# A change to a kernel

A Trainium2 kernel in raw Bass. Each change is traced through the code before it is run; then its result is given, and at the end why.

## The kernel

This version passes the check below. Parts that the changes do not touch are left out, as marked.

~~~python
from contextlib import ExitStack
import concourse.bass as bass
from concourse import mybir
ALU = mybir.AluOpType
ACT = mybir.ActivationFunctionType
AX = mybir.AxisListType
F32 = mybir.dt.float32
F16 = mybir.dt.float16
U32 = mybir.dt.uint32
P = 128
HEADS = 16
DH = 64
EPS = 1e-5
FOLD_BITS = 7
XN_BITS = 8
PROB_BITS = 14
WF_BITS = 12
FLOOR = 1e-15
def flamingo_layer(nc, x, ctx_in, g_xattn, g_ffn, wq, wk, wv, wo, bo, ffn_w, ffn_b, logits, u, out):
    B, SQ, D = x.shape
    _, J, CD = ctx_in.shape
    ID = HEADS * DH
    HJ = HEADS * J
    NOPS = ffn_w.shape[0]
    KT = D // P
    CT = CD // P
    HP = ID // P
    BJ = B * J
    NQ = SQ // P
    NC = -(-HJ // P)
    PW = 2 * J
    CORE = DH
    REST = J - CORE
    MAIN = HEADS * CORE // P
    BODY = (NC - 1) * P
    TAIL = HJ - BODY
    TH = TAIL // 2
# ... lines 38 to 40 left out
    FOURS = HP // 2
    assert BODY == (MAIN + 1) * P and TAIL % 2 == 0 and TAIL + TH <= P
    HB = 512 // J
    BANKS = [(h, min(h + HB, HEADS)) for h in range(0, HEADS, HB)]
    NT = B * NQ
    RING = 2 * B
# ... lines 47 to 53 stand in the diff
        def sb(name, shape, dt=F32):
            return stack.enter_context(nc.sbuf_tensor(name, shape, dt))
        def sem(name):
            return stack.enter_context(nc.semaphore(name))
        class Carve:
            def __init__(self, base):
                self.base, self.at = base, 0
            def take(self, words):
                self.at += words
                return self.base[:, self.at - words:self.at]
        A_WORDS = B * HJ
        fold_area = sb("fold_area", [P, KT * A_WORDS])
# ... lines 66 to 69 left out
        c.at = A_WORDS
# ... lines 71 to 73 left out
        c.at = 2 * A_WORDS
# ... lines 75 to 77 left out
        c.at = 3 * A_WORDS
# ... lines 79 to 87 left out
        def at(start, words):
            return work[:, start:start + words]
        xr = at(0, RING * D).rearrange("p (r n) -> p r n", r=RING)
        vT = at(D, HP * BJ).rearrange("p (h n) -> p h n", h=HP)
        c = Carve(work)
        c.at = RING * D
# ... lines 94 to 96 left out
        room_b = c.take(D)
# ... lines 98 to 103 left out
        wf_split = c.take(PRODUCTS * D).bitcast(F16).rearrange("p (m s k n) -> p m s k n", m=PRODUCTS, s=2, k=2)
        x2T_at = c.at
        x2T = c.take(PRODUCTS * HD).bitcast(F16)
        x2s = c.take(D).bitcast(F16)
        room_a = c.take(D)
        room_c = c.take(HD)
        bias = c.take(D)
        assert c.at == 16592
# ... lines 112 to 117 stand in the diff
        c = Carve(work)
        c.at = folds
        kT = c.take(HP * BJ).rearrange("p (h n) -> p h n", h=HP)
        wqT = c.take(HP * D).rearrange("p (h n) -> p h n", h=HP)
        k_stage = [c.take(2 * BJ).rearrange("p (e n) -> p e n", e=2),
                   at(D + HP * BJ, 2 * BJ).rearrange("p (e n) -> p e n", e=2)]
        assert c.at <= x2T_at and D + HP * BJ + 2 * BJ <= RING * D
        free = x2T_at + KT * D
# ... lines 126 to 137 left out
        scale_v, scale_q, scale_f, back_o = red[:, 44:45], red[:, 45:46], red[:, 46:47], red[:, 47:48]
# ... lines 139 to 142 left out
        exp_scale, o_scale, f_scale = cst[:, 0:1], cst[:, 1:2], cst[:, 2:3]
# ... lines 144 to 151 left out
        banks = stack.enter_context(nc.psum_tensor("banks", [P, 8, 512], F32))
# ... lines 153 to 175 left out
        v_staged, v_stage_hi, v_stage_lo = sem("v_staged"), sem("v_stage_hi"), sem("v_stage_lo")
        k_staged, k_stage_hi, k_stage_lo = sem("k_staged"), sem("k_stage_hi"), sem("k_stage_lo")
        pick_step, idx_ready, gate_ready = sem("pick_step"), sem("idx_ready"), sem("gate_ready")
        exp_scale_ready, o_scale_ready, f_scale_ready, bias_ready = (
            sem("exp_scale_ready"), sem("o_scale_ready"), sem("f_scale_ready"), sem("bias_ready"))
        bo_loaded, bo_parts, bo_ready, bo_set = sem("bo_loaded"), sem("bo_parts"), sem("bo_ready"), sem("bo_set")
        wf_again, wf_summed = sem("wf_again"), sem("wf_summed")
        x_loaded = [sem(f"x_loaded{r}") for r in range(RING)]
        turn_due = sem("turn_due")
        out_stored = [sem(f"out_stored{r}") for r in range(RING)]
        x_stats, x_var, ve1_ready, x_rstd, xn_ready = (
            sem("x_stats"), sem("x_var"), sem("ve1_ready"), sem("x_rstd"), sem("xn_ready"))
        x_hi, x_lo, xT_turned = sem("x_hi"), sem("x_lo"), sem("xT_turned")
        s_done, mx_ready, nmx_ready, exp_done = sem("s_done"), sem("mx_ready"), sem("nmx_ready"), sem("exp_done")
        rsum_ready, p_ready, p_hi, p_lo, pT_turned, pad_zeroed = (
            sem("rsum_ready"), sem("p_ready"), sem("p_hi"), sem("p_lo"), sem("pT_turned"), sem("pad_zeroed"))
# ... lines 192 to 199 stand in the diff
        def valid(o):
            return not isinstance(o, int) or 0 <= o < NT // RING
        def nth(o, m, per=1):
            return o * (RING * per) + m * per
        def nth_pair(o, m, per=1):
            return o * (RING // 2 * per) + m // 2 * per
        def number(o, m):
            return o * RING + m if isinstance(o, int) else None
        def is_tile(o, m, *n):
            return number(o, m) in n
        def positive(o, m, back):
# ... lines 211 to 218 stand in the diff
        def group_place(g):
            start = 2 * g * 2 * HD
            count = 1 if g == 3 else 2
            return x2T[:, start:start + count * 2 * HD].rearrange("p (s j k n) -> p s j k n", s=2, j=count, k=2)
        def group_stage(g):
            return x2s[:, 0:2 * (HD if g == 3 else D)].rearrange("p (s n) -> p s n", s=2)
# ... lines 225 to 237 stand in the diff
        def xT_place(o, m):
            return xT_second if is_tile(o, m, 1) else xT
        PIECES = [(0, 2), (2, 3)]
        EARLY = BANKS[1][1] * CORE // P
        def turned_early(o, m):
            return is_tile(o, m, 0, NT - 1)
        def heads_of(piece):
            return BANKS[piece[0]][0], BANKS[piece[1] - 1][1]
# ... lines 246 to 260 left out
        ROUND = [0, 4, 6, 2]
# ... lines 262 to 265 left out
        PROJECT, REMAINDER, VALUE, SPREAD, TURN, KEY, PASS = range(7)
# ... lines 267 to 279 left out
        def visited_last(place):
            last = place - len(ROUND)
# ... lines 282 to 301 left out
        def pair_of_heads(k, s, h):
            four, a = h // 2, h % 2
            cols = a_split[k][:, s, :, 4 * four * J:4 * (four + 1) * J].rearrange("p b (e r j) -> p e b r j", e=2, r=2)
# ... lines 305 to 316 left out
        def low(lo, value, scale, hi):
            return nc.vector.scalar_tensor_tensor(out=lo, in0=value, scalar=scale, in1=hi, op0=ALU.mult, op1=ALU.subtract)
        @block.sync
        def _(sp):
            for b in range(B):
                sp.dma_start(ctx_raw[:, b, :], ctx_in[b, :, :]).then_inc(ctx_loaded[b], 16)
            for n, (h0, h1) in enumerate(V_PIECES):
                cols = slice(h0 * P, h1 * P)
# ... lines 325 to 328 left out
            for n in range(4):
                rows = slice(n * HP // 4, (n + 1) * HP // 4)
                sp.dma_start(wo_raw[:, rows, :], wo.rearrange("(h p) n -> p h n", p=P)[:, rows, :]).then_inc(wo_loaded[n], 16)
            for n in range(2):
                cols = slice(n * ID // 2, (n + 1) * ID // 2)
# ... lines 334 to 337 left out
            for n in range(2):
                rows = slice(n * KT // 2, (n + 1) * KT // 2)
                sp.dma_start(wq_raw[:, rows, :], wq.rearrange("(k p) n -> p k n", p=P)[:, rows, :]).then_inc(wq_loaded[n], 16)
            sp.dma_start(xr[:, 0, :], x[0, 0:P, :]).then_inc(x_loaded[0], 16)
            def due(semaphore, count):
                sp.wait_ge(semaphore, count)
                sp.sem_inc(turn_due, 1)
# ... lines 345 to 350 left out
            def load_x(ol, ml):
# ... lines 352 to 355 left out
                batch, rows = rows_of(ol, ml)
# ... lines 357 to 372 left out
            sp.dma_start(xr[:, 1, :], x[1, 0:P, :]).then_inc(x_loaded[1], 16)
# ... lines 374 to 377 left out
            sp.dma_start(wf_raw, ffn_w[bass.ds(op, 1), :, :].rearrange("o (k p) n -> p (o k) n", p=P)).then_inc(wf_again, 16)
            sp.wait_ge(k_stage_lo, key_staged_before(UNITS))
            turn_x(0, 1)
# ... lines 381 to 392 stand in the diff
                        if positive(*pair, 2):
                            due(f_done, nth_pair(*pair, PRODUCTS))
                        turn_group(2)
                    for lag in (2, 3):
                        ol, ml = tile(o, m, lag)
                        if valid(ol):
# ... lines 399 to 404 stand in the diff
                else:
                    pair = tile(o, m, -3)
                    if valid(pair[0]) and paired(*pair):
                        due(x2_lo, nth_pair(*pair, GROUPS) + 1)
# ... lines 409 to 416 stand in the diff
                        due(x2_lo, nth_pair(*pair, GROUPS) + 2)
# ... lines 418 to 425 stand in the diff
                    if not positive(o, m, 1):
                        sp.wait_ge(pad_zeroed, 2)
                    elif not early:
                        due(o_done, nth(o, m))
                    if is_tile(o, m, 1):
                        sp.dma_start(bias, ffn_b[bass.ds(op, 1), :].to_broadcast([P, D])).then_inc(bias_loaded, 16)
                    if early:
                        for s, half_ready in enumerate((p_hi, p_lo)):
                            due(half_ready, nth(o, m, 4) + 2)
                            sp.dma_start_transpose(turned[:, s * NC:s * NC + EARLY, :],
                                                   ps[:, s * LOW:s * LOW + EARLY * P]).then_inc(pT_parts[s], 16)
                    due(p_tail, nth(o, m) + 1)
                    if early:
                        sp.dma_start_transpose(turned[:, EARLY:NC, :], ps[:, EARLY * P:LOW]).then_inc(pT_parts[2], 16)
                    due(p_lo, nth(o, m, 4) + 4)
# ... lines 441 to 468 stand in the diff
            pool.wait_ge(ident_zero, 1)
            nc.gpsimd.affine_select(out=ident, in_=ident, compare_op=ALU.not_equal, fill=1.0, base=0,
                                    pattern=[[-1, P]], channel_multiplier=1).then_inc(ident_ready, 1)
# ... lines 472 to 478 left out
            def x_scale(q1, b1):
                pool.wait_ge(x_var, nth(q1, b1) + 1)
                nc.gpsimd.tensor_tensor(ve1, mv1[:, 1:2], eps, ALU.add).then_inc(ve1_ready, 1)
                nc.gpsimd.tensor_tensor(nmean1, mv1[:, 0:1], neg_one, ALU.mult).then_inc(ve1_ready, 1)
# ... lines 483 to 487 left out
            def side_split(t):
# ... lines 489 to 493 left out
                for n, at in enumerate((P + TAIL, 3 * P + TAIL)):
                    half = slice(P + n * TH, P + (n + 1) * TH)
# ... lines 496 to 541 left out
            def step(o, m):
                on, mn = tile(o, m, 2)
                o2, m2 = tile(o, m, -2)
# ... lines 545 to 549 left out
                if valid(o2):
                    pool.wait_ge(x2n_ready, nth(o2, m2) + 1)
                if valid(o2) and m % 2 == 1 and paired(o2, m2):
                    pair = nth_pair(o2, m2, GROUPS)
                    left, right = slice(0, HD), slice(HD, D)
                    if positive(o2, m2, 2):
                        pool.wait_ge(x2_lo, pair)
                    nc.gpsimd.tensor_tensor(room_c, room_b[:, left], room_b[:, right], ALU.add).then_inc(x2_summed, 1)
                    pool.wait_ge(x2_summed, pair + 1)
                    nc.gpsimd.tensor_tensor(room_b[:, left], room_a[:, left], room_b[:, left], ALU.subtract).then_inc(x2_summed, 1)
                    pool.wait_ge(x2_summed, pair + 2)
                    pool.wait_ge(x2_lo, pair + 1)
                    nc.gpsimd.tensor_tensor(room_a[:, left], room_c, room_a[:, left], ALU.subtract).then_inc(x2_summed, 1)
                    pool.wait_ge(x2_summed, pair + 3)
                    nc.gpsimd.tensor_tensor(room_a[:, right], room_a[:, right], room_a[:, left], ALU.subtract).then_inc(x2_summed, 1)
                if valid(o2):
# ... lines 566 to 572 stand in the diff
                if is_tile(o, m, 0):
                    weights_summed()
            steps(pool, step)
        @block.scalar
        def _(act):
            for b in range(B):
                act.wait_ge(ctxT_done, b + 1)
                nc.scalar.copy(ctxT[:, :, b * J:(b + 1) * J],
                               banks[:, b, 0:CT * J].rearrange("p (k n) -> p k n", k=CT)).then_inc(ctxT_copied, 1)
# ... lines 582 to 613 left out
            def side_copied(t):
# ... lines 615 to 619 left out
                for e in range(2):
                    place = side_stage[t % 2].rearrange("p b (i e m) -> p b i e m", i=FOURS, e=2)[:, :, :, e, :]
# ... lines 622 to 678 left out
            def probs_high(o, m, n):
# ... lines 680 to 689 left out
                nc.scalar.activation(by_core(ps[:, h0 * CORE:h1 * CORE]), values[:, :, 0:CORE], ACT.Copy,
                                     scale=2.0 ** PROB_BITS).then_inc(p_hi, 1)
                nc.scalar.activation(by_rest(ps[:, MAIN * P + h0 * REST:MAIN * P + h1 * REST]), values[:, :, CORE:J], ACT.Copy,
                                     scale=2.0 ** PROB_BITS).then_inc(p_hi, 1)
            def group_high(g, value):
                nc.scalar.activation(group_stage(g)[:, 0, :], value, ACT.Copy, scale=2.0 ** XN_BITS).then_inc(x2_hi, 1)
            def group_high_of(o, m, g):
                if positive(o, m, 2) or g > 0:
                    act.wait_ge(x2T_turned, nth_pair(o, m, 16 * GROUPS) + 16 * g)
                if g == 0:
                    act.wait_ge(x2n_ready, nth(o, m) + 1)
                    if is_tile(o, m, 0):
                        act.wait_ge(wf_lo, PRODUCTS)
                    group_high(0, room_a)
                elif g == 1:
                    act.wait_ge(x2n_ready, nth(o, m) + 2)
                    act.wait_ge(x2_summed, nth_pair(o, m, GROUPS) + 2)
                    group_high(1, room_b)
                elif g == 2:
                    act.wait_ge(x2_summed, nth_pair(o, m, GROUPS) + 4)
                    group_high(2, room_a)
# ... lines 711 to 721 stand in the diff
                act.wait_ge(scale_f_ready, 1)
                act.wait_ge(wf_again, 16)
                for i in places:
                    if i == 4:
                        act.wait_ge(wf_summed, 4)
                    part = (b11, b21, t2, b12, t1, t4, b22)[i]
                    nc.scalar.activation(wf_split[:, i, 0], part, ACT.Copy, scale=scale_f).then_inc(wf_hi, 1)
            def step(o, m):
# ... lines 730 to 742 stand in the diff
                if is_tile(o, m, 2):
                    act.wait_ge(bias_loaded, 16)
# ... lines 745 to 753 stand in the diff
                    probs_high(o, m, 1)
                    act.wait_ge(p_hi, nth(o, m, 4) + 4)
                    nc.scalar.copy(ps.rearrange("p (s n) -> p s n", s=2)[:, :, HJ:HJ + TH],
                                   ps[:, BODY:HJ].rearrange("p (s n) -> p s n", s=2)).then_inc(p_tail, 1)
                if is_tile(o, m, 0):
# ... lines 759 to 766 stand in the diff
            draw_logits, shifted_logits = pick[0:1, 0:8], pick[0:1, 16:24]
            dve.wait_ge(small_loaded, 32)
            nc.vector.reduce_max(pick[0:1, 34:35], draw_logits, AX.X).then_inc(pick_step, 1)
            dve.wait_ge(pick_step, 1)
            nc.vector.tensor_scalar(shifted_logits, draw_logits, pick[0:1, 34:35], None, ALU.subtract).then_inc(pick_step, 1)
            dve.wait_ge(pick_step, 6)
            nc.vector.tensor_scalar(pick[0:1, 56:64], shifted_logits, pick[0:1, 33:34], None, ALU.subtract).then_inc(pick_step, 1)
            dve.wait_ge(pick_step, 7)
            nc.vector.tensor_tensor(pick[0:1, 64:72], pick[0:1, 56:64], pick[0:1, 48:56], ALU.subtract).then_inc(pick_step, 1)
# ... lines 776 to 932 left out
            def probs_low(o, m, n):
# ... lines 934 to 937 left out
                cols = slice(h0 * CORE, h1 * CORE)
                low(by_core(lo[:, cols]), values[:, :, 0:CORE], 2.0 ** PROB_BITS, by_core(hi[:, cols])).then_inc(p_lo, 1)
                cols = slice(MAIN * P + h0 * REST, MAIN * P + h1 * REST)
                low(by_rest(lo[:, cols]), values[:, :, CORE:J], 2.0 ** PROB_BITS, by_rest(hi[:, cols])).then_inc(p_lo, 1)
            def attention_sum(o, m):
                dve.wait_ge(o_done, nth(o, m) + 1)
                if not positive(o, m, 1):
                    dve.wait_ge(o_scale_ready, 2)
                nc.vector.scalar_tensor_tensor(out=xr[:, m, :], in0=o_ps, scalar=o_scale, in1=xr[:, m, :],
                                               op0=ALU.mult, op1=ALU.add).then_inc(x2_ready, 1)
                dve.wait_ge(x2_ready, nth(o, m) + 1)
                nc.vector.bn_stats(bn2, xr[:, m, :]).then_inc(x2_stats, 1)
            def x2_variance(o, m):
                nc.vector.bn_aggr(mv2, bn2).then_inc(x2_var, 1)
            def x2_normalized(o, m):
# ... lines 953 to 960 stand in the diff
            def group_low(g, value):
                low(group_stage(g)[:, 1, :], value, 2.0 ** XN_BITS, group_stage(g)[:, 0, :]).then_inc(x2_lo, 1)
            def group_low_of(o, m, g):
# ... lines 964 to 971 stand in the diff
                tile_half = (0, 0, 1, 1, 1, 1, 0)[i]
                cols = (slice(0, HD), slice(0, HD), slice(0, HD), slice(HD, D), slice(HD, D), slice(0, HD), slice(HD, D))[i]
                half = xr[:, m + tile_half, cols]
                dve.wait_ge(f_done, nth_pair(o, m, PRODUCTS) + done)
                if i == 0:
                    dve.wait_ge(x2b_ready, nth(o, m) + 2)
                    if not positive(o, m, 2):
                        dve.wait_ge(f_scale_ready, 1)
                if i in (1, 5):
                    dve.wait_ge(f_added, nth_pair(o, m, PRODUCTS) + i + (0 if i == 1 else -2))
# ... lines 982 to 992 stand in the diff
                t1, t2, t4 = wf_sum
                for n, i in enumerate(places):
                    part = (b11, b21, t2, b12, t1, t4, b22)[i]
# ... lines 996 to 1002 stand in the diff
                op, mp = tile(o, m, -1)
                o2, m2 = tile(o, m, -2)
                ended = tile(o, m, -6)
                pair = tile(o, m, -4 if even else -3)
                begun = tile(o, m, -4 if even else -5)
                grouped = valid(pair[0]) and paired(*pair)
                multiplied = valid(begun[0]) and paired(*begun)
                if even and valid(ended[0]) and paired(*ended):
                    added(*ended, 6)
                if not even and multiplied:
                    added(*begun, 2)
                    added(*begun, 3)
                if valid(o2):
                    dve.wait_ge(x2_stats, nth(o2, m2) + 1)
                if is_tile(o, m, 0):
                    x_low(o1, m1)
                if valid(o):
# ... lines 1020 to 1027 stand in the diff
                    maxima(o, m, 1)
                if valid(o2):
                    x2_normalized(o2, m2)
                if valid(o):
                    maxima(o, m, 2)
                if valid(o1) and not is_tile(o, m, 0):
# ... lines 1034 to 1038 left out
                if multiplied:
                    added(*begun, 0 if even else 4)
                    added(*begun, 1 if even else 5)
                if valid(o):
# ... lines 1043 to 1050 stand in the diff
                    dve.wait_ge(x_stats, nth(on, mn) + 1)
                if valid(o):
                    softmax(o, m, 1)
                if valid(on):
                    x_variance()
# ... lines 1056 to 1070 stand in the diff
            def split_products(ps, lhs, rhs, first, last, onto=False):
                for n, (l, r) in enumerate(((0, 0), (0, 1), (1, 0))):
                    mm = nc.tensor.matmul(ps, lhs(l), rhs(r), start=first and n == 0, stop=last and n == 2, skip_group_check=onto)
                return mm
            def spread(m, bank, at=0):
                pe.wait_ge(amax_ready[m], 1)
                nc.tensor.transpose(banks[:, bank, at:at + P], amax[:, m:m + 1].to_broadcast([P, P]), ident).then_inc(amax_spread[m], 1)
# ... lines 1078 to 1082 left out
            for b in range(B):
                pe.wait_ge(ctx_loaded[b], 16)
                for k in range(CT):
                    mm = nc.tensor.transpose(banks[:, b, k * J:(k + 1) * J], ctx_raw[:, b, k * P:(k + 1) * P], ident[0:J, 0:J])
# ... lines 1087 to 1089 left out
            for h in range(HP):
# ... lines 1091 to 1093 left out
                for k in range(CT):
                    mm = nc.tensor.matmul(banks[:, h, 0:BJ], wv_raw[:, k, h * P:(h + 1) * P], ctxT[:, k, :],
                                          start=k == 0, stop=k == CT - 1)
                mm.then_inc(v_done, 1)
            def keys_of(h):
                if h % (HP // 2) == 0:
                    pe.wait_ge(wk_loaded[h // (HP // 2)], 16)
                for k in range(CT):
                    mm = nc.tensor.matmul(banks[:, pair_of(PROJECT, h // 2) + h % 2, 0:BJ], wk_raw[:, k, h * P:(h + 1) * P], ctxT[:, k, :],
                                          start=k == 0, stop=k == CT - 1)
                mm.then_inc(k_done, 1)
            def query_turned(n):
# ... lines 1106 to 1108 left out
                for h in (2 * n, 2 * n + 1):
                    for k in range(KT):
                        mm = nc.tensor.transpose(banks[:, pair_of(TURN, n) + h % 2, k * P:(k + 1) * P],
                                                 wq_raw[:, k, h * P:(h + 1) * P], ident)
                    mm.then_inc(wqT_done, 1)
            def taken_before(place):
                last = visited_last(place)
# ... lines 1116 to 1205 left out
            def scores(o, m):
                pe.wait_ge(xT_turned, nth(o, m, 16) + 16)
                turned = xT_place(o, m)
                for n, (h0, h1) in enumerate(BANKS):
# ... lines 1210 to 1217 left out
                    for k in LAST_FOLDED:
                        if is_tile(o, m, 0) and k == LAST_FOLDED[-1]:
                            heads_folded(n)
                        mm = split_products(s_bank(m, n), lambda s: turned[:, s, k, :],
                                            lambda s: a_split[k][:, s, m % B, h0 * J:h1 * J], k == LAST_FOLDED[0], k == LAST_FOLDED[-1])
                    mm.then_inc(s_done, 1)
            def attention(o, m):
                b, turned, early = m % B, probs_place(o, m), turned_early(o, m)
                turns = 16 if is_tile(o, m, 0) else 32
                if early:
                    pe.wait_ge(pT_parts[0], turns)
                else:
                    pe.wait_ge(pT_turned, nth(o, m, 16) + 16)
                if positive(o, m, 1):
                    pe.wait_ge(x2_ready, nth(o, m))
                else:
                    all_folded()
                    pe.wait_ge(vw_lo, highs_after(VALUES - 1))
                    pe.wait_ge(v_stage_lo, len(STAGED_VALUES))
                    pe.wait_ge(side_turned, 16 * KT)
                    pe.wait_ge(bo_set, 16 * 2 * B)
                def values_of(s, ch):
                    return vw[:, b, s, ch, :] if ch < MAIN else vw_side[:, :, b, 2 * s, :]
                if early:
                    for ch in range(EARLY):
                        for s in range(2):
                            nc.tensor.matmul(o_ps, turned[:, ch, :], values_of(s, ch), start=(ch, s) == (0, 0), stop=False)
                    pe.wait_ge(pT_parts[1], turns)
                    for ch in range(EARLY):
                        nc.tensor.matmul(o_ps, turned[:, NC + ch, :], values_of(0, ch), start=False, stop=False)
                    pe.wait_ge(pT_parts[2], turns)
                    for ch in range(EARLY, NC - 1):
                        for s in range(2):
                            nc.tensor.matmul(o_ps, turned[:, ch, :], values_of(s, ch), start=False, stop=False)
                    pe.wait_ge(pT_turned, nth(o, m, 16) + 16)
                    for ch in range(EARLY, NC - 1):
                        nc.tensor.matmul(o_ps, turned[:, NC + ch, :], values_of(0, ch), start=False, stop=False)
                else:
                    for ch in range(NC - 1):
                        split_products(o_ps, lambda s: turned[:, s * NC + ch, :], lambda s: values_of(s, ch), ch == 0, False)
                rows = TAIL + TH + 1
                for s in range(2):
                    mm = nc.tensor.matmul(o_ps, turned[0:rows, s * NC + NC - 1, :], vw_side[0:rows, :, b, 2 * s + 1, :],
                                          start=False, stop=s == 1)
                mm.then_inc(o_done, 1)
            def product(o, m, i):
                pair = nth_pair(o, m, PRODUCTS)
                place = (chain, side_sum, chain, cross, chain, cross, chain)[i]
                start = i in (0, 1, 3)
                if i == 0:
                    if not positive(o, m, 2):
                        pe.wait_ge(wf_lo, PRODUCTS)
                    else:
                        pe.wait_ge(f_added, pair)
                    pe.wait_ge(x2T_turned, nth_pair(o, m, 16 * GROUPS) + 16)
                if i == 2:
                    pe.wait_ge(x2T_turned, nth_pair(o, m, 16 * GROUPS) + 48)
                if i == 4:
                    pe.wait_ge(x2T_turned, nth_pair(o, m, 16 * GROUPS) + 64)
                if i in (2, 4, 5, 6):
                    pe.wait_ge(f_added, pair + {2: 1, 4: 3, 5: 4, 6: 5}[i])
                x2 = operand(i)
                for k in range(2):
# ... lines 1281 to 1306 stand in the diff
                multiplied = valid(begun[0]) and paired(*begun)
                if valid(o):
                    scores(o, m)
                if multiplied:
                    product(*begun, 0 if even else 4)
# ... lines 1312 to 1329 stand in the diff
def kernel(**inputs):
    import numpy as np
    import concourse.bacc as bacc
# ... lines 1333 to 1345 left out
~~~

## The check

Each version is built for the chip and then run in the instruction-level simulator with its race detector on. The run must end, and the outputs must be finite and agree with the reference within bounds. A version can fail by a data race, a semaphore race, a deadlock, NaN or inf, wrong values, a read of memory that it has not written, or a refusal by the build. The simulator fills memory that was never written with NaN and refuses most reads of bytes that still belong to an earlier tile. The race detector takes semaphore waits and drains, with what follows from them, as order. Queue order serves between TensorE's matmuls and transposes, except in the row-tile case below; on another engine it does not order a compute instruction's write after an earlier compute instruction's read, whatever the distance. It also counts as data races, when nothing orders them, two engines on one PSUM bank and 32-partition quadrant, reads included; two matmuls from different row tiles of one tiling mode into one bank and quadrant; and two Pool instructions in which different Q7 cores both read or both write the same 16 partitions, the cores being counted from each operand's start partition. A wait on an engine's compute instruction covers its earlier compute instructions. Most reads of SBUF or PSUM bytes last written under another tensor's name are refused, padding included.

## Change 1, to the kernel above

~~~diff
--- before.py
+++ after.py
@@ -47,7 +47,7 @@
     FIRST = 6
     LOOPS = (NT - 2 - FIRST) // RING
     HD = D // 2
-    PAIRS = NT // 2 - 2
+    PAIRS = NT // 2 - 1
     PRODUCTS = 7
     assert B == 4 and D == 512 and len(BANKS) == 3 and (NT - 2 - FIRST) % RING == 0
     with ExitStack() as stack:
@@ -112,6 +112,12 @@
         ident = bias[:, 0:P]
         xT_second = xr[:, RING - 1, :].bitcast(F16).rearrange("p (s k n) -> p s k n", s=2, k=KT)
         pT_last = fold_area[:, 0:KEYS // 2].bitcast(F16).rearrange("p (c n) -> p c n", n=P)
+        c = Carve(fold_area)
+        c.at = A_WORDS
+        lone_stage = [c.take(D).bitcast(F16).rearrange("p (s n) -> p s n", s=2) for _ in range(2)]
+        lone_turned = [c.take(D).bitcast(F16).rearrange("p (s j k n) -> p s j k n", s=2, j=2, k=2) for _ in range(2)]
+        corner_raw = c.take(D).rearrange("p (k n) -> p k n", k=2)
+        corner_split = c.take(D).bitcast(F16).rearrange("p (s k n) -> p s k n", s=2, k=2)
         wf_raw = at(x2T_at, KT * D).rearrange("p (k n) -> p k n", k=KT)
         wf_quarter = [[wf_raw[:, 2 * r:2 * r + 2, n * HD:(n + 1) * HD] for n in range(2)] for r in range(2)]
         wf_sum = [room.rearrange("p (k n) -> p k n", k=2) for room in (xr[:, RING - 2, :], xr[:, RING - 1, :], room_b)]
@@ -192,8 +198,11 @@
         p_tail, pT_parts = sem("p_tail"), [sem(f"pT_part{i}") for i in range(3)]
         o_done, x2_ready, x2_stats, x2_var, ve2_ready, x2_rstd, x2n_ready, x2b_ready = (
             sem("o_done"), sem("x2_ready"), sem("x2_stats"), sem("x2_var"), sem("ve2_ready"), sem("x2_rstd"), sem("x2n_ready"), sem("x2b_ready"))
-        x2_summed, x2_hi, x2_lo, x2T_turned, x2T_high = sem("x2_summed"), sem("x2_hi"), sem("x2_lo"), sem("x2T_turned"), sem("x2T_high")
+        x2_summed, x2_hi, x2_lo, x2T_turned = sem("x2_summed"), sem("x2_hi"), sem("x2_lo"), sem("x2T_turned")
         f_done, f_added, out_ready = sem("f_done"), sem("f_added"), sem("out_ready")
+        x2_lone_hi, x2_lone_lo, f_lone = sem("x2_lone_hi"), sem("x2_lone_lo"), sem("f_lone")
+        x2T_high, x2T_low = ([sem(f"{w}{n}") for n in range(2)] for w in ("x2T_high", "x2T_low"))
+        corner_loaded, corner_hi, corner_lo = sem("corner_loaded"), sem("corner_hi"), sem("corner_lo")
         block = stack.enter_context(nc.Block())
         def tile(o, m, lag):
             return o + (m + lag) // RING, (m + lag) % RING
@@ -211,8 +220,6 @@
             return not isinstance(o, int) or o * RING + m - back >= 0
         def paired(o, m):
             return not isinstance(o, int) or 0 <= o * RING + m < 2 * PAIRS
-        def alone(o, m):
-            return isinstance(o, int) and 2 * PAIRS <= o * RING + m < NT
         def rows_of(o, m):
             return m % B, bass.ds((o * 2 + m // B) * P, P)
         GROUPS = 4
@@ -225,13 +232,8 @@
         def operand(i):
             g, j = ((0, 0), (0, 1), (2, 0), (1, 0), (3, 0), (1, 1), (2, 1))[i]
             return group_place(g)[:, :, j]
-        LONE = {2 * PAIRS: (0, 6), 2 * PAIRS + 1: (1, 7), 2 * PAIRS + 2: (2, 5), 2 * PAIRS + 3: (0, 0)}
-        def lone_place(n):
-            return group_place(LONE[n][0])
-        def lone_bank(n):
-            return banks[:, LONE[n][1], :]
-        def groups_before(n):
-            return GROUPS * PAIRS + n - 2 * PAIRS
+        def lone_bank(n, half):
+            return banks[:, 2 * (n - 2 * PAIRS) + half, 0:HD]
         AS_LOADED, AS_SUMMED = (0, 1, 6), (4, 3, 2, 5)
         def xn_place(o, m):
             return room_b if is_tile(o, m, 0, 1) else xn_late
@@ -381,12 +383,9 @@
             def step(o, m):
                 o1, m1 = tile(o, m, 1)
                 if m % 2 == 0:
-                    ended, ended_next = tile(o, m, -6), tile(o, m, -5)
-                    if valid(ended[0]) and paired(*ended):
-                        sp.wait_ge(f_added, nth_pair(*ended, PRODUCTS) + PRODUCTS)
-                        for tile_done in (ended, ended_next):
-                            batch, rows = rows_of(*tile_done)
-                            sp.dma_start(out[batch, rows, :], xr[:, tile_done[1], :]).then_inc(out_stored[tile_done[1]], 16)
+                    ended = tile(o, m, -6)
+                    if valid(ended[0]) and paired(*ended) and not is_tile(o, m, NT):
+                        store_pair(*ended)
                     pair = tile(o, m, -4)
                     if valid(pair[0]) and paired(*pair):
                         due(x2_lo, nth_pair(*pair, GROUPS) + 3)
@@ -399,6 +398,8 @@
                             load_x(ol, ml)
                     if valid(o1) and not is_tile(o, m, 0):
                         turn_x(o1, m1)
+                    if is_tile(o, m, NT):
+                        turn_lone(NT - 2)
                     if valid(pair[0]) and paired(*pair):
                         due(x2_lo, nth_pair(*pair, GROUPS) + 4)
                         turn_group(3)
@@ -409,8 +410,6 @@
                         if positive(*pair, 2):
                             due(f_done, nth_pair(*pair, PRODUCTS) - PRODUCTS + 2)
                         turn_group(0)
-                    if is_tile(*pair, 2 * PAIRS):
-                        turn_lone(2 * PAIRS)
                     if valid(o1):
                         turn_x(o1, m1)
                     if valid(pair[0]) and paired(*pair):
@@ -418,8 +417,9 @@
                         if positive(*pair, 2):
                             due(f_done, nth_pair(*pair, PRODUCTS) - PRODUCTS + 6)
                         turn_group(1)
-                    if is_tile(*pair, 2 * PAIRS):
-                        turn_lone(2 * PAIRS + 1)
+                if is_tile(o, m, NT - 1):
+                    sp.wait_ge(s_done, len(BANKS) * NT)
+                    sp.dma_start(corner_raw, ffn_w[bass.ds(op, 1), 0:HD, HD:D].rearrange("o (k p) n -> p (o k) n", p=P)).then_inc(corner_loaded, 16)
                 if valid(o):
                     turned = probs_place(o, m)
                     early = turned_early(o, m)
@@ -441,28 +441,37 @@
                     start = NC + EARLY if early else 0
                     sp.dma_start_transpose(turned[:, start:, :], ps[:, start * P:]).then_inc(pT_turned, 16)
                 if is_tile(o, m, NT):
-                    turn_lone(NT - 2)
+                    store_pair(*tile(o, m, -6))
                 if is_tile(o, m, NT + 1):
                     turn_lone(NT - 1)
-                    store_lone(2 * PAIRS)
-                    store_lone(2 * PAIRS + 1)
+                    store_pair(*tile(o, m, -5))
                     store_lone(NT - 2)
                     store_lone(NT - 1)
+            def store_pair(o, m):
+                sp.wait_ge(f_added, nth_pair(o, m, PRODUCTS) + PRODUCTS)
+                for half in range(2):
+                    batch, rows = rows_of(o, m + half)
+                    sp.dma_start(out[batch, rows, :], xr[:, m + half, :]).then_inc(out_stored[m + half], 16)
             def turn_lone(n):
-                place, stage = lone_place(n), group_stage(0)
-                due(x2_hi, groups_before(n) + 1)
-                due(f_done, PRODUCTS * (PAIRS - 1) + {0: 2, 1: 6, 2: PRODUCTS, 3: PRODUCTS + 1}[n - 2 * PAIRS])
-                sp.dma_start_transpose(place[:, 0].rearrange("p j k n -> p (j k) n"), stage[:, 0, :]).then_inc(x2T_high, 16)
-                due(x2_lo, groups_before(n) + 1)
-                sp.dma_start_transpose(place[:, 1].rearrange("p j k n -> p (j k) n"), stage[:, 1, :]).then_inc(x2T_turned, 16)
+                place, stage = lone_turned[n - 2 * PAIRS], lone_stage[n - 2 * PAIRS]
+                due(x2_lone_hi, n - 2 * PAIRS + 1)
+                sp.dma_start_transpose(place[:, 0].rearrange("p j k n -> p (j k) n"), stage[:, 0, :]).then_inc(x2T_high[n - 2 * PAIRS], 16)
+                due(x2_lone_lo, n - 2 * PAIRS + 1)
+                sp.dma_start_transpose(place[:, 1].rearrange("p j k n -> p (j k) n"), stage[:, 1, :]).then_inc(x2T_low[n - 2 * PAIRS], 16)
             def store_lone(n):
                 o, m = tile(0, 0, n)
                 batch, rows = rows_of(o, m)
-                sp.wait_ge(out_ready, n - 2 * PAIRS + 1)
-                sp.dma_start(out[batch, rows, :], xr[:, m, :]).then_inc(out_stored[m], 16)
+                if n == NT - 1:
+                    for half in range(2):
+                        cols = slice(half * HD, (half + 1) * HD)
+                        sp.wait_ge(out_ready, 2 * (n - 2 * PAIRS) + half + 1)
+                        sp.dma_start(out[batch, rows, cols], xr[:, m, cols]).then_inc(out_stored[m], 16)
+                else:
+                    sp.wait_ge(out_ready, 2 * (n - 2 * PAIRS) + 2)
+                    sp.dma_start(out[batch, rows, :], xr[:, m, :]).then_inc(out_stored[m], 16)
             steps(sp, step)
             for r in range(RING):
-                sp.wait_ge(out_stored[r], 16 * (NT // RING))
+                sp.wait_ge(out_stored[r], 16 * (NT // RING) + (16 if r == (NT - 1) % RING else 0))
         @block.gpsimd
         def _(pool):
             nc.gpsimd.memset(ident, 0.0).then_inc(ident_zero, 1)
@@ -566,7 +575,7 @@
                     if is_tile(o2, m2, 0):
                         pool.wait_ge(bias_ready, 1)
                     if is_tile(o2, m2, NT - 2, NT - 1):
-                        pool.wait_ge(x2_lo, groups_before(number(o2, m2)) + 1)
+                        pool.wait_ge(x2_lone_lo, number(o2, m2) - 2 * PAIRS + 1)
                     nc.gpsimd.tensor_tensor(xr[:, m2, :], xr[:, m2, :], bias, ALU.add).then_inc(x2b_ready, 1)
                 if valid(on):
                     x_scale(on, mn)
@@ -711,11 +720,12 @@
                 else:
                     group_high(3, room_c)
             def lone_high(n):
-                act.wait_ge(x2T_turned, 16 * groups_before(n))
-                if n > 2 * PAIRS:
-                    act.wait_ge(x2T_high, 16 * (n - 2 * PAIRS))
                 act.wait_ge(x2n_ready, n + 1)
-                group_high(0, room_b if n % 2 else room_a)
+                nc.scalar.activation(lone_stage[n - 2 * PAIRS][:, 0, :], room_b if n % 2 else room_a, ACT.Copy,
+                                     scale=2.0 ** XN_BITS).then_inc(x2_lone_hi, 1)
+            def corner_high():
+                act.wait_ge(corner_loaded, 16)
+                nc.scalar.activation(corner_split[:, 0], corner_raw, ACT.Copy, scale=scale_f).then_inc(corner_hi, 1)
             def weights_high(places):
                 (b11, b12), (b21, b22) = wf_quarter
                 t1, t2, t4 = wf_sum
@@ -730,13 +740,13 @@
                 o1, m1 = tile(o, m, 1)
                 pair = tile(o, m, -4 if m % 2 == 0 else -3)
                 grouped = valid(pair[0]) and paired(*pair)
+                if is_tile(o, m, NT + 1):
+                    lone_high(NT - 1)
                 if valid(o1):
                     x_normalized(o1, m1)
                     x_high(o1, m1)
                 if grouped:
                     group_high_of(*pair, 2 if m % 2 == 0 else 0)
-                if m % 2 == 1 and is_tile(*pair, 2 * PAIRS):
-                    lone_high(2 * PAIRS)
                 if valid(o):
                     exponentials(o, m, 0)
                     exponentials(o, m, 1)
@@ -745,9 +755,10 @@
                     act.wait_ge(gate_ready, 1)
                     nc.scalar.activation(bias, bias, ACT.Copy, scale=gates[:, 1:2]).then_inc(bias_ready, 1)
                 if grouped:
+                    if is_tile(o, m, NT):
+                        corner_high()
+                        lone_high(NT - 2)
                     group_high_of(*pair, 3 if m % 2 == 0 else 1)
-                if m % 2 == 1 and is_tile(*pair, 2 * PAIRS):
-                    lone_high(2 * PAIRS + 1)
                 if valid(o):
                     exponentials(o, m, 2)
                     probs_high(o, m, 0)
@@ -759,8 +770,6 @@
                     weights_high(AS_LOADED)
                 if is_tile(o, m, 1):
                     weights_high(AS_SUMMED)
-                if is_tile(o, m, NT, NT + 1):
-                    lone_high(number(o, m) - 2)
             steps(act, step)
         @block.vector
         def _(dve):
@@ -953,8 +962,6 @@
                 dve.wait_ge(x2_rstd, nth(o, m) + 1)
                 if m % 2 == 1 and not positive(o, m, 2):
                     dve.wait_ge(wf_lo, PRODUCTS)
-                elif is_tile(o, m, NT - 2, NT - 1):
-                    dve.wait_ge(x2_lo, groups_before(number(o, m) - 2) + 1)
                 elif positive(o, m, 2):
                     dve.wait_ge(x2_lo, nth_pair(o, m, GROUPS) - (1 if m % 2 == 0 else 2))
                 nc.vector.tensor_scalar(room_b if m % 2 else room_a, xr[:, m, :], mv2[:, 0:1], rstd2, ALU.subtract, ALU.mult).then_inc(x2n_ready, 1)
@@ -964,8 +971,13 @@
                 dve.wait_ge(x2_hi, nth_pair(o, m, GROUPS) + g + 1)
                 group_low(g, (room_a, room_b, room_a, room_c)[g])
             def lone_low(n):
-                dve.wait_ge(x2_hi, groups_before(n) + 1)
-                group_low(0, room_b if n % 2 else room_a)
+                dve.wait_ge(x2_lone_hi, n - 2 * PAIRS + 1)
+                low(lone_stage[n - 2 * PAIRS][:, 1, :], room_b if n % 2 else room_a, 2.0 ** XN_BITS,
+                    lone_stage[n - 2 * PAIRS][:, 0, :]).then_inc(x2_lone_lo, 1)
+            def corner_low():
+                dve.wait_ge(corner_hi, 1)
+                nc.vector.scalar_tensor_tensor(out=corner_split[:, 1], in0=corner_raw, scalar=scale_f, in1=corner_split[:, 0],
+                                               op0=ALU.mult, op1=ALU.subtract).then_inc(corner_lo, 1)
             def added(o, m, i):
                 part = (chain, side_sum, chain, cross, chain, cross, chain)[i]
                 done = (1, 2, 3, 4, 5, 6, 7)[i]
@@ -982,11 +994,12 @@
                 if i == 4:
                     dve.wait_ge(f_added, nth_pair(o, m, PRODUCTS) + i)
                 nc.vector.scalar_tensor_tensor(out=half, in0=part, scalar=f_scale, in1=half, op0=ALU.mult, op1=ALU.add).then_inc(f_added, 1)
-            def lone_output(n):
+            def lone_output(n, half):
                 o, m = tile(0, 0, n)
-                dve.wait_ge(f_done, PRODUCTS * PAIRS + n - 2 * PAIRS + 1)
+                cols = slice(half * HD, (half + 1) * HD)
+                dve.wait_ge(f_lone, 2 * (n - 2 * PAIRS) + half + 1)
                 dve.wait_ge(x2b_ready, n + 1)
-                nc.vector.scalar_tensor_tensor(out=xr[:, m, :], in0=lone_bank(n), scalar=f_scale, in1=xr[:, m, :],
+                nc.vector.scalar_tensor_tensor(out=xr[:, m, cols], in0=lone_bank(n, half), scalar=f_scale, in1=xr[:, m, cols],
                                                op0=ALU.mult, op1=ALU.add).then_inc(out_ready, 1)
             def weights_low(places, highs):
                 (b11, b12), (b21, b22) = wf_quarter
@@ -996,7 +1009,36 @@
                     dve.wait_ge(wf_hi, highs + n + 1)
                     nc.vector.scalar_tensor_tensor(out=wf_split[:, i, 1], in0=part, scalar=scale_f, in1=wf_split[:, i, 0],
                                                    op0=ALU.mult, op1=ALU.subtract).then_inc(wf_lo, 1)
+            def last_steps():
+                pair, left, last = tile(0, 0, NT - 4), tile(0, 0, NT - 2), tile(0, 0, NT - 1)
+                added(*tile(0, 0, NT - 6), 6)
+                dve.wait_ge(x2_stats, NT - 1)
+                x2_variance(*left)
+                group_low_of(*pair, 2)
+                x2_normalized(*left)
+                corner_low()
+                lone_low(NT - 2)
+                group_low_of(*pair, 3)
+                added(*pair, 0)
+                attention_sum(*last)
+                dve.wait_ge(x2_stats, NT)
+                x2_variance(*last)
+                added(*pair, 1)
+                x2_normalized(*last)
+                added(*pair, 2)
+                lone_low(NT - 1)
+                added(*pair, 3)
+                lone_output(NT - 2, 0)
+                lone_output(NT - 2, 1)
+                for i in range(4, PRODUCTS):
+                    added(*pair, i)
+                lone_output(NT - 1, 0)
+                lone_output(NT - 1, 1)
             def step(o, m):
+                if is_tile(o, m, NT):
+                    last_steps()
+                if is_tile(o, m, NT, NT + 1):
+                    return
                 even = m % 2 == 0
                 o1, m1 = tile(o, m, 1)
                 on, mn = tile(o, m, 2)
@@ -1020,8 +1062,6 @@
                     maxima(o, m, 0)
                 if grouped:
                     group_low_of(*pair, 2 if even else 0)
-                if not even and is_tile(*pair, 2 * PAIRS):
-                    lone_low(2 * PAIRS)
                 if valid(o2):
                     x2_variance(o2, m2)
                 if valid(o):
@@ -1043,8 +1083,6 @@
                     softmax(o, m, 0)
                 if grouped:
                     group_low_of(*pair, 3 if even else 1)
-                if not even and is_tile(*pair, 2 * PAIRS):
-                    lone_low(2 * PAIRS + 1)
                 if valid(on):
                     x_moments(on, mn)
                 if valid(on):
@@ -1056,15 +1094,8 @@
                 if valid(o):
                     probs_low(o, m, 0)
                     probs_low(o, m, 1)
-                if is_tile(o, m, NT, NT + 1):
-                    lone_low(number(o, m) - 2)
                 if valid(op):
                     attention_sum(op, mp)
-                if is_tile(o, m, NT + 1):
-                    lone_output(2 * PAIRS)
-                    lone_output(2 * PAIRS + 1)
-                    lone_output(NT - 2)
-                    lone_output(NT - 1)
             steps(dve, step)
         @block.tensor
         def _(pe):
@@ -1281,26 +1312,37 @@
                     mm = split_products(place, lambda s: x2[:, s, k, :], lambda s: wf_split[:, i, s, k, :], start and k == 0, k == 1, i in (2, 4, 5, 6))
                 mm.then_inc(f_done, 1)
             def lone(n):
-                turned, place = lone_place(n), lone_bank(n)
-                if n == 2 * PAIRS:
-                    pe.wait_ge(f_added, PRODUCTS * PAIRS - 1)
+                turned = lone_turned[n - 2 * PAIRS]
                 if n == NT - 2:
-                    pe.wait_ge(f_added, PRODUCTS * PAIRS)
-                if n == NT - 1:
-                    pe.wait_ge(exp_done, HEADS * (NT - 1))
+                    pe.wait_ge(exp_done, HEADS * NT)
+                    pe.wait_ge(corner_lo, 1)
                 for s in range(2):
-                    pe.wait_ge(x2T_high if s == 0 else x2T_turned,
-                               16 * (n - 2 * PAIRS + 1) if s == 0 else 16 * (groups_before(n) + 1))
+                    pe.wait_ge((x2T_high if s == 0 else x2T_low)[n - 2 * PAIRS], 16)
                     for half in range(2):
-                        parts = ((0, 0), (1, 1)) if half == 0 else ((0, 0), (0, 4), (1, 6))
-                        for j, i in parts:
+                        blocks = (wf_split[:, 0], wf_split[:, 1]) if half == 0 else (corner_split, wf_split[:, 6])
+                        for j, block in enumerate(blocks):
                             for k in range(2):
                                 for r in range(2 - s):
-                                    mm = nc.tensor.matmul(place[:, half * HD:(half + 1) * HD], turned[:, s, j, k, :], wf_split[:, i, r, k, :],
-                                                          start=s == 0 and half == 0 and (j, i, k, r) == (0, 0, 0, 0),
-                                                          stop=s == 1 and half == 1 and (i, k) == (6, 1))
-                mm.then_inc(f_done, 1)
+                                    mm = nc.tensor.matmul(lone_bank(n, half), turned[:, s, j, k, :], block[:, r, k, :],
+                                                          start=(s, j, k, r) == (0, 0, 0, 0), stop=(s, j, k) == (1, 1, 1))
+                        if s == 1:
+                            mm.then_inc(f_lone, 1)
+            def last_steps():
+                pair, last = tile(0, 0, NT - 4), tile(0, 0, NT - 1)
+                product(*pair, 0)
+                attention(*last)
+                product(*pair, 1)
+                product(*pair, 2)
+                product(*pair, 3)
+                lone(NT - 2)
+                for i in range(4, PRODUCTS):
+                    product(*pair, i)
+                lone(NT - 1)
             def step(o, m):
+                if is_tile(o, m, NT):
+                    last_steps()
+                if is_tile(o, m, NT, NT + 1):
+                    return
                 even = m % 2 == 0
                 op, mp = tile(o, m, -1)
                 begun = tile(o, m, -4 if even else -5)
@@ -1312,18 +1354,11 @@
                     product(*begun, 1 if even else 5)
                 if valid(op):
                     attention(op, mp)
-                if is_tile(o, m, NT):
-                    lone(2 * PAIRS)
                 if multiplied and even:
                     product(*begun, 2)
                     product(*begun, 3)
                 if multiplied and not even:
                     product(*begun, 6)
-                if is_tile(o, m, NT):
-                    lone(2 * PAIRS + 1)
-                    lone(NT - 2)
-                if is_tile(o, m, NT + 1):
-                    lone(NT - 1)
             steps(pe, step)
 _INS = ["x", "ctx_768", "g_xattn", "g_ffn", "L0_xattn_Wq", "L0_xattn_Wk", "L0_xattn_Wv", "L0_xattn_Wo", "L0_xattn_bo",
         "L0_ffn_W", "L0_ffn_b", "L0_ffn_logits", "L0_ffn_u"]
~~~

### Trace

1. Hunks in diff order.
 - `PAIRS` becomes `NT // 2 - 1`, so tiles 0..NT-3 are paired and only NT-2 and NT-1 are lone.
 - New views `lone_stage`, `lone_turned`, `corner_raw`, `corner_split` are carved from `fold_area` at `A_WORDS`.
 - New semaphores; `x2T_high` and `x2T_low` become one per lone tile.
 - `alone`, `LONE`, `lone_place`, `groups_before` go; `lone_bank` is now banks 0..3, columns 0:HD.
 - SP: `store_pair`, placement of `turn_lone`, a DMA of the corner weights, half-row stores for NT-1, a larger final `out_stored` wait.
 - Pool: bias add waits `x2_lone_lo`.
 - ACT: `lone_high`, `corner_high` and their places.
 - DVE: `lone_low`, `corner_low`, `lone_output` by halves, `last_steps`; a removed wait in `x2_normalized`.
 - PE: `lone` with corner blocks, `last_steps`.

2. Space and shapes. B=4, D=512, RING=8, and three score banks make J 73..85, so `A_WORDS` = 64J is at least 4672 words. The new views take 2·512 + 2·512 + 512 + 512 = 3072 words, inside region 1 of `fold_area`. One `lone_turned` is 1024 fp16 = 2·2·2·128, `corner_split` 2·2·256, `corner_raw` 2·256; all match. All keep the name `fold_area`, and each is written before its read below.

3. Does the corner DMA overwrite folded weights still read? `a_split` is read by PE in `scores`. SP does `sp.wait_ge(s_done, len(BANKS) * NT)` first; three increments per tile make 3NT the end of all scores. ACT writes `lone_stage[0]` only after `corner_high` waited `corner_loaded`; DVE follows `corner_hi` and `x2_lone_hi`; the transposes follow `x2_lone_hi`. Each write descends from that wait. `pT_last` starts at word 0 and ends at `KEYS // 2`; the value of `KEYS` is left out, as are the carves at lines 71-73.

4. Can that SP wait block its producer? In step NT-1, SP first turns groups 0 and 1 of pair NT-4. Group 1 needs `f_done` 7p-1 (p = (NT-4)/2), which is product 5 of pair NT-6. PE runs scores(NT-1) before products 4 and 5, and xT for NT-1 was turned in step NT-2. No cycle.

5. Lone arithmetic. Half 0 uses `wf_split[:, 0]` (b11) and `[:, 1]` (b21); half 1 uses the corner, rows 0:HD and columns HD:D (b12), and `[:, 6]` (b22). That is the plain block product. s=0 takes r 0 and 1, s=1 takes r=0: hi·hi, hi·lo, lo·hi. Scales are `2**XN_BITS` and `scale_f`, undone by `f_scale`. Any later reuse of `scale_f`'s column in `red` would lie in lines left out.

6. PSUM. Each half has its own bank, so its start at (0,0,0,0) clears nothing of the other half; the Trainium skill's PSUM page says a first matmul clears the whole bank's bits over its quadrants. Are banks 0..3 free? Their assignment is left out, but the old code constrains it: banks 6, 7 and 5 were taken on `f_added` waits alone, and bank 0 on `exp_done` 16(NT-1). That fits scores rotating over banks 0..3, where tile m=7 starts at bank 21 mod 4 = 1 and m=6 at bank 2, so bank 0 was last used by NT-2, with `o_ps` at 4. The new wait `HEADS * NT` covers all four, and the DVE maxima precede the exponentials. An `o_ps` in 0 or 1 would collide, since `lone(NT-2)` waits only `added(0)` before `attention_sum(NT-1)`; the pattern speaks against that.

7. f_lone: half 0 and half 1 each increment at s=1, giving 1,2 then 3,4; `lone_output` waits `2*(n-2*PAIRS)+half+1`. DVE reads bank 0 while PE writes bank 1: different banks.

8. Could the new PE and DVE orders lock?
 - DVE begins with `added(NT-6, 6)`, so f_added is 7p and PE's product 0 may go.
 - attention(NT-1) needs x2_ready NT-1, given in DVE's step NT-1.
 - DVE `group_low_of(2)` follows ACT's group 2; normalize NT-2 feeds `lone_high(NT-2)`; corner_low, lone_low and group_low 3 match ACT's order corner, lone, group 3.
 - SP turns group 2, lone NT-2, group 3 in that order.
 - `added(0)` gives 7p+1, opening product 2; attention_sum(NT-1) needs only attention, issued earlier.
 - Products 1, 2, 3 and lone(NT-2) proceed. Product 4 wants 7p+3, from added 0..2, issued before DVE waits on f_lone. Product 5 wants 7p+4, added 3, also earlier; product 6 wants added 4.
 No circle closes.

9. The removed wait in `x2_normalized`. For NT-2 the remaining branch gives `x2_lo` ≥ 4(p+1)-1 = 4p+3: group 2's low is done, and behind it ACT's read of `room_a` and Pool's sums. For NT-1 it is 4p+2, group 1, the last user of `room_b`. `mv2` and `bn2` on DVE: x2_variance(NT-1) follows `lone_low(NT-2)`, whose wait on x2_lone_hi goes through x2n_ready NT-1, so the earlier read is ordered.

10. Does `added` rely on the old neighbours? Targets are tile0-left (0,1), tile1-left (2,5), tile1-right (3,4), tile0-right (6); waits at i=1 (+1), 4 (+4) and 5 (+3) order each repeat.

11. Pool step NT-1 now sums pair NT-4, since NT-3 is paired; step NT+1 has o2=NT-1, unpaired. Bias adds wait lone_lo 1 and 2, and lone_output(NT-2) and (NT-1) wait x2b_ready NT-1 and NT. ACT and SP at NT+1 have pair NT-2, unpaired, so no extra group appears.

12. Stores. At NT SP stores NT-6 after f_added 7p; at NT+1 `tile(o, m, -5)` is NT-4 on 7p+7. Slot 7 gets one extra 16, and the final wait adds 16 for `(NT - 1) % RING` = 7; only the full total meets it. Each lone transpose has its own semaphore. Waiters on `turn_due`, if any, are left out.

13. Weighing. No printed line gives a fault. The riskiest new access is the reuse of `fold_area` and score banks 0..3, closed by `sp.wait_ge(s_done, len(BANKS) * NT)` and `pe.wait_ge(exp_done, HEADS * NT)`. The forecast is a pass, with leftover doubt about hidden bank and carve lines.

Verdict before the run: it passes the check (chance of passing: 83 in 100).

### Result

The version passed the check. It also gave the right result on a Trainium2 chip.

## Why change 1 passed

A near version failed with a semaphore race:

~~~text
SemaphoreRace: SP (I-706) increments semaphore 241:x2T_high from 16 to 32 and is not ordered after PE (I-5657)'s wait for it >= 16, which can be met by SP (I-694) (incremented it to 16) and also by this update: on hardware the wait may pass after either.
~~~

From that version to this one (the hunks that bear on the fault; one other is left out):

~~~diff
--- before.py
+++ after.py
@@ -199,7 +199,8 @@
         o_done, x2_ready, x2_stats, x2_var, ve2_ready, x2_rstd, x2n_ready, x2b_ready = (
             sem("o_done"), sem("x2_ready"), sem("x2_stats"), sem("x2_var"), sem("ve2_ready"), sem("x2_rstd"), sem("x2n_ready"), sem("x2b_ready"))
-        x2_summed, x2_hi, x2_lo, x2T_turned, x2T_high = sem("x2_summed"), sem("x2_hi"), sem("x2_lo"), sem("x2T_turned"), sem("x2T_high")
+        x2_summed, x2_hi, x2_lo, x2T_turned = sem("x2_summed"), sem("x2_hi"), sem("x2_lo"), sem("x2T_turned")
         f_done, f_added, out_ready = sem("f_done"), sem("f_added"), sem("out_ready")
-        x2_lone_hi, x2_lone_lo, x2T_low, f_lone = sem("x2_lone_hi"), sem("x2_lone_lo"), sem("x2T_low"), sem("f_lone")
+        x2_lone_hi, x2_lone_lo, f_lone = sem("x2_lone_hi"), sem("x2_lone_lo"), sem("f_lone")
+        x2T_high, x2T_low = ([sem(f"{w}{n}") for n in range(2)] for w in ("x2T_high", "x2T_low"))
         corner_loaded, corner_hi, corner_lo = sem("corner_loaded"), sem("corner_hi"), sem("corner_lo")
         block = stack.enter_context(nc.Block())
@@ -457,7 +456,7 @@
                 place, stage = lone_turned[n - 2 * PAIRS], lone_stage[n - 2 * PAIRS]
                 due(x2_lone_hi, n - 2 * PAIRS + 1)
-                sp.dma_start_transpose(place[:, 0].rearrange("p j k n -> p (j k) n"), stage[:, 0, :]).then_inc(x2T_high, 16)
+                sp.dma_start_transpose(place[:, 0].rearrange("p j k n -> p (j k) n"), stage[:, 0, :]).then_inc(x2T_high[n - 2 * PAIRS], 16)
                 due(x2_lone_lo, n - 2 * PAIRS + 1)
-                sp.dma_start_transpose(place[:, 1].rearrange("p j k n -> p (j k) n"), stage[:, 1, :]).then_inc(x2T_low, 16)
+                sp.dma_start_transpose(place[:, 1].rearrange("p j k n -> p (j k) n"), stage[:, 1, :]).then_inc(x2T_low[n - 2 * PAIRS], 16)
             def store_lone(n):
                 o, m = tile(0, 0, n)
@@ -1319,5 +1318,5 @@
                     pe.wait_ge(corner_lo, 1)
                 for s in range(2):
-                    pe.wait_ge(x2T_high if s == 0 else x2T_low, 16 * (n - 2 * PAIRS + 1))
+                    pe.wait_ge((x2T_high if s == 0 else x2T_low)[n - 2 * PAIRS], 16)
                     for half in range(2):
                         blocks = (wf_split[:, 0], wf_split[:, 1]) if half == 0 else (corner_split, wf_split[:, 6])
~~~

The easiest thing to break was the count that tells PE a lone tile's transposed operand has landed. `turn_lone(NT - 2)` and `turn_lone(NT - 1)` both run on SP, and nothing holds the second until the first has landed or PE has passed its wait for the first. `lone_high(NT - 1)` waits only `x2n_ready`. That comes from `x2_normalized(*last)` after `attention_sum(*last)`, and PE issues `attention(*last)` before `lone(NT - 2)`.

The near version counted both high transposes on one `x2T_high`, with waits of 16 and 32. Its message names SP I-706 raising it from 16 to 32, unordered with PE I-5657's wait for 16, which SP I-694 should meet. By the message, either increment can meet that wait. The Trainium skill's DMA page gives the same rule: partial counts from two DMAs in flight can fill a wait, so each in-flight slot needs its own semaphore.

This version has `x2T_high[n - 2 * PAIRS]` and `x2T_low[n - 2 * PAIRS]`, each raised once by 16 and waited for at 16. The low pair shared one semaphore in the near version too; the message does not name it.

The kernel before the change also shared `x2T_high`. There `act.wait_ge(x2T_high, 16 * (n - 2 * PAIRS))` in `lone_high` likely protected it, by holding the next staging until the earlier transpose had landed. The change removes that wait.

The trace in hindsight. Step 12 closed the real risk with "Each lone transpose has its own semaphore", though it gave no reason why sharing fails, and step 13 ranked other accesses as riskiest.

Step 2 is false in "three score banks make J 73..85". Three banks need `HB` of 6 or 7, so J is 65..85. The assert on `BODY` narrows this to 73..80, and `TAIL + TH <= P` to 73..77. The minimum of 4672 words still holds.

Step 6 rested on a guessed rotation of score banks and place of `o_ps`. Step 3 left `KEYS` and the carves open, step 5 the `red` column, and step 12 waiters on `turn_due`. The pass shows that no race, deadlock or wrong value came from these; it does not print the layouts.

To carry over. When a change drops the wait that kept one DMA transpose behind the previous one's completion, check whether both still count on one semaphore; if a wait takes only a partial count of them and nothing else orders the later increment after that wait or after the increments which it counted, each transpose in flight needs its own.
